# A change to a kernel

A Trainium2 kernel in raw Bass for eight cores. Each change is traced through the code before it is run; then its result is given, and at the end why.

## The inputs

The reference program's inputs, by name, type and shape, before any split over the cores:

~~~text
L0_attn_hidden_states: float32 [8, 2048, 2048]
L0_attn_Wq: float32 [2048, 2048]
L0_attn_Wk: float32 [2048, 2048]
L0_attn_Wv: float32 [2048, 2048]
L0_attn_Wo: float32 [2048, 2048]
L0_ffn_gate_w: float32 [32, 2048]
L0_ffn_Rg: float32 [128, 2048]
L0_ffn_Ru: float32 [128, 2048]
L0_ffn_Rd: float32 [128, 1408]
L0_ffn_Ug: float32 [32, 128, 128]
L0_ffn_Cg: float32 [32, 1408, 128]
L0_ffn_Uu: float32 [32, 128, 128]
L0_ffn_Cu: float32 [32, 1408, 128]
L0_ffn_Ud: float32 [32, 128, 128]
L0_ffn_Cd: float32 [32, 2048, 128]
L0_ffn_s_Rg: float32 [128, 2048]
L0_ffn_s_Ug: float32 [128, 128]
L0_ffn_s_Cg: float32 [2816, 128]
L0_ffn_s_Ru: float32 [128, 2048]
L0_ffn_s_Uu: float32 [128, 128]
L0_ffn_s_Cu: float32 [2816, 128]
L0_ffn_s_Rd: float32 [128, 2816]
L0_ffn_s_Ud: float32 [128, 128]
L0_ffn_s_Cd: float32 [2048, 128]
~~~

## The kernel

This version passes the check below. Parts that the changes do not touch are left out, as marked.

~~~python
import numpy as np
from contextlib import ExitStack
import concourse.bass as bass
import concourse.mybir as mybir
from concourse.bass_utils import run_bass_kernel_spmd
F32 = mybir.dt.float32
BF16 = mybir.dt.bfloat16
U32 = mybir.dt.uint32
AF = mybir.ActivationFunctionType
ALU = mybir.AluOpType
AX = mybir.AxisListType
B, S, H = 8, 2048, 2048
NH, HD = 32, 64
NHC = 16
E, I, R = 32, 1408, 128
NIC = 11
SI, NSC = 2816, 22
QT, NQT = 512, 4
EXPCAP = float(2 ** 30)
NT = 16
MT = 256
NM = 63
NLANE, PERLANE = 4, 16
XW = 260
XW2 = XW // 2
NOWHERE = 1 << 20
def _prep_inputs(ins):
    T = lambda a: np.ascontiguousarray(np.asarray(a).T.astype(np.float32, copy=False))
    d = {}
    d["WqT"] = T(ins["L0_attn_Wq"]); d["WkT"] = T(ins["L0_attn_Wk"])
    d["WvT"] = T(ins["L0_attn_Wv"]); d["WoT"] = T(ins["L0_attn_Wo"])
    d["rowT"] = np.ascontiguousarray(np.concatenate(
        [T(ins["L0_ffn_Rg"]), T(ins["L0_ffn_Ru"]), T(ins["L0_ffn_gate_w"])], axis=1))
    d["RdT"] = T(ins["L0_ffn_Rd"])
    tp = lambda a: np.transpose(np.asarray(a).astype(np.float32, copy=False), (0, 2, 1))
    d["U3T"] = np.ascontiguousarray(np.concatenate(
        [tp(ins["L0_ffn_Ug"]), tp(ins["L0_ffn_Uu"]), tp(ins["L0_ffn_Ud"])], axis=2)).reshape(E * R, 3 * R)
    d["CguT"] = np.ascontiguousarray(np.concatenate(
        [tp(ins["L0_ffn_Cg"]), tp(ins["L0_ffn_Cu"])], axis=2)).reshape(E * R, 2 * I)
    d["CdT"] = np.ascontiguousarray(tp(ins["L0_ffn_Cd"])).reshape(E * R, H)
    d["sRgT"] = T(ins["L0_ffn_s_Rg"]); d["sRuT"] = T(ins["L0_ffn_s_Ru"])
    d["sU3T"] = np.ascontiguousarray(np.concatenate(
        [T(ins["L0_ffn_s_Ug"]), T(ins["L0_ffn_s_Uu"]), T(ins["L0_ffn_s_Ud"])], axis=1))
    d["sCgT"] = T(ins["L0_ffn_s_Cg"]); d["sCuT"] = T(ins["L0_ffn_s_Cu"])
    d["sRdT"] = T(ins["L0_ffn_s_Rd"]); d["sCdT"] = T(ins["L0_ffn_s_Cd"])
    tri = np.tril(np.ones((128, 128), np.float32))
    d["c_trineg"] = -tri
    d["c_compneg"] = tri - 1.0
    d["c_before"] = np.triu(np.ones((128, 128), np.float32), 1)
    d["c_ones"] = np.ones((128, 128), np.float32)
    d["c_ident"] = np.eye(128, dtype=np.float32)
    key = 2 * np.arange(128)[:, None, None] + np.arange(2)[None, :, None]
    d["c_cap"] = np.where(key < np.arange(256)[None, None, :], EXPCAP, 0.0).astype(np.float32).reshape(128, 512)
    rows = lambda a: np.ascontiguousarray(np.broadcast_to(np.asarray(a, np.float32).reshape(1, -1), (128, np.size(a))))
    e = np.arange(E)
    d["c_iota"] = rows(e)
    d["c_tile"] = rows(np.arange(64))
    d["c_thr"] = rows(MT * np.arange(8))
    d["c_upto"] = rows((e[None, :] <= e[:, None]).astype(np.float32))
    p = np.arange(128)
    m = np.arange(NT)
    d["c_dst"] = np.ascontiguousarray((np.arange(4)[None, None, :] * S + m[None, :, None] * 128
                                       + p[:, None, None]).astype(np.float32).reshape(128, 64))
    col = np.zeros((128, 3), np.float32)
    col[:, 0] = p
    col[1:, 1] = E * R
    col[:, 2] = 4 * S + p
    d["c_col"] = col
    return d
DRAM_SHAPES = {
# ... lines 71 to 76 left out
    "c_ident": [128, 128], "c_cap": [128, 512], "c_iota": [128, E], "c_tile": [128, 64], "c_thr": [128, 8],
    "c_upto": [128, E * E], "c_dst": [128, 64], "c_col": [128, 3],
}
NCHUNK = 8
def attention_plan():
    groups = [(hp, qt, g, 256 if g == 2 * qt + 1 else 0)
              for hp in range(NHC) for qt in range(NQT) for g in range(2 * qt + 1, -1, -1)]
    per = len(groups) // NHC
    slots, done = {}, {}
    for hp in range(1, NHC):
        for n in range(4 * NCHUNK):
            c, part = divmod(n, 4)
            s = n * 55 // 32
            slots[(hp - 1) * per + s // 3, s % 3] = (hp, c, part)
            if part == 3:
                done[(hp - 1) * per + s // 3, s % 3] = hp * NCHUNK + c
    return groups, slots, done
GAP = 8
def feed_forward_plan():
# ... lines 96 to 99 left out
            t += GAP
        start[u] = t
        t += NSC if u[0] == "S" else 6
    end = t + 20
    at = {}
    def put(t, place, item):
        at.setdefault(t, {}).setdefault(place, []).append(item)
    for u in units:
# ... lines 108 to 130 left out
    first = start["M", 2]
    for n in range(64 * 16 // 4):
        put(first + n * 4 // 3, 4, ("V", n // 4, n % 4))
    order, ring = [("low", 0, 0, 0, p) for p in range(4)] + [("ranks",)], 0
    order += [("low", 1, 0, 1, p) for p in range(4)] + [("ring", 0, "zg", ("S", 0), 0), ("ring", 1, "zu", ("S", 0), 0)]
    ring = 2
    for t in range(end):
# ... lines 138 to 144 left out
def by_vector(kind, unit, i):
    if kind in ("x", "zd"):
        return True
    return kind == "y" and (i % 2 == 1 if unit[0] == "S" else i in (2, 6))
def build_program():
    nc = bass.Bass("TRN2", target_bir_lowering=False)
    dx = nc.dram_tensor("x", [S, H], F32, kind="ExternalInput").ap()
    dout = nc.dram_tensor("out", [S, H], F32, kind="ExternalOutput").ap()
    dr = {k: nc.dram_tensor(k, shp, F32, kind="ExternalInput").ap() for k, shp in DRAM_SHAPES.items()}
    d_xs = nc.dram_tensor("scr_slots", [64 * MT, XW2], U32, kind="Internal").ap()
    d_y = nc.dram_tensor("scr_y", [4 * S + 128, H], F32, kind="Internal").ap()
    d_v = nc.dram_tensor("scr_v", [S, H], BF16, kind="Internal").ap()
    zp0 = nc.alloc_psum_tensor("zp0", [128, 1024], F32)
    pL = nc.alloc_psum_tensor("pL", [128, 1024], F32)
    po = nc.alloc_psum_tensor("po", [128, 512], F32)
    pq = nc.alloc_psum_tensor("pq", [128, 512], F32)
    zp1 = nc.alloc_psum_tensor("zp1", [128, 1024], F32)
    bank = [zp0.ap()[:, 0:512], zp0.ap()[:, 512:1024], pL.ap()[:, 0:512], pL.ap()[:, 512:1024], po.ap(), pq.ap(),
            zp1.ap()[:, 0:512], zp1.ap()[:, 512:1024]]
# ... lines 164 to 167 left out
    G_BANK, U_BANK, V_BANK, D_BANK, RING = (0, 1), (2, 3), 4, 5, (6, 7)
    def sb(name, shape, dtype, scope=None):
        if scope is None:
            return nc.alloc_sbuf_tensor(name, shape, dtype)
        return scope.enter_context(nc.sbuf_tensor(name, shape, dtype))
    t_tri = sb("tri", [128, 128], BF16)
    t_comp = sb("comp", [128, 128], BF16)
    t_idb = sb("idb", [128, 128], BF16)
    t_cap = sb("cap", [128, 512], BF16)
    s_wo123 = ExitStack()
    t_wo = [None] + [sb(f"wo{i}", [128, NHC * QT], BF16, s_wo123) for i in range(1, 4)]
    s_wo123.close()
    s_x = ExitStack()
    t_xnF = sb("xnF", [128, NHC * S], BF16, s_x)
    s_ff = ExitStack()
    t_before = sb("before", [128, 128], BF16, s_ff)
# ... lines 184 to 187 left out
    t_dst = sb("dst", [128, 64], F32, s_ff)
# ... lines 189 to 193 left out
    t_w4 = sb("w4", [128, 64], F32, s_ff)
    t_pos = sb("pos", [128, 64], U32, s_ff)
    t_widx = sb("widx", [128, 64], U32, s_ff)
    t_rows = sb("rows", [128, NT * 2 * XW2], U32, s_ff)
    t_xt = [sb(f"xt{i}", [128, 2 * XW2], U32, s_ff) for i in range(6)]
    t_zin = sb("zin", [128, 512], BF16, s_ff)
    t_zz = [sb(f"zz{i}", [128, 1024], BF16, s_ff) for i in range(2)]
# ... lines 201 to 204 left out
    s_zr = ExitStack()
    t_zrow = [sb(f"zrow{i}", [128, 4 * XW2], U32, s_zr) for i in range(2)]
    s_zr.close()
    t_yst = [sb(f"yst{i}", [128, H], F32, s_ff) for i in range(2)]
    t_vst = [sb(f"vst{i}", [128, 512], BF16, s_ff) for i in range(3)]
    s_wv = ExitStack()
    t_wv = [sb(f"wv{i}", [128, NHC * 512], BF16, s_wv) for i in range(2)]
# ... lines 212 to 224 left out
    t_rw = sb("rw", [128, NHC * 288], BF16, s_p)
# ... lines 226 to 239 left out
    t_same = sb("same", [128, 64], F32, s_d)
# ... lines 241 to 244 left out
    t_sum = sb("sum", [128, 2 * NT], F32, s_d)
# ... lines 246 to 252 left out
    s_ff.close()
    s_at = ExitStack()
    t_oF = sb("oF", [128, NHC * S], BF16, s_at)
    t_wo[0] = sb("wo0", [128, NHC * QT], BF16, s_at)
    s_a2 = ExitStack()
    t_w = [sb(n, [128, NHC * 128], BF16, s_a2) for n in ("wq", "wk")]
    t_q = [sb(f"q{i}", [128, S], BF16, s_a2) for i in range(2)]
    t_k = [sb(f"k{i}", [128, S], BF16, s_a2) for i in range(2)]
    t_vtok = [sb(f"vtok{i}", [128, NHC * 128], BF16, s_a2) for i in range(2)]
    t_e = [[sb(f"e{i}{h}", [128, 2 * QT], BF16, s_a2) for h in "AB"] for i in range(3)]
    t_sp = [sb(f"sp{i}", [128, 2 * QT], BF16, s_a2) for i in range(3)]
    t_y = [sb(f"y{i}", [128, 2 * QT], BF16, s_a2) for i in range(2)]
    s_a2.close()
    t_ost = [sb(f"ost{i}", [128, H], F32, s_at) for i in range(3)]
    s_at.close()
    s_x.close()
    sem = nc.alloc_semaphore
    s_const = sem("const_loaded")
    s_rw = sem("row_weights_loaded")
    s_xl = [sem(f"x_loaded{i}") for i in range(3)]
    s_shw = sem("shared_weights_loaded")
    s_init = sem("slots_initialised")
    s_scat = [sem(f"rows_scattered{i}") for i in range(2)]
# ... lines 276 to 278 left out
    s_wcd = [sem(f"cd_loaded{i}") for i in range(NLANE)]
    s_wv = [sem(f"wv_loaded{i}") for i in range(2)]
    s_yst = [sem(f"y_stored{i}") for i in range(2)]
    s_ysc = [sem(f"y_scattered{i}") for i in range(2)]
    s_vst = [sem(f"v_stored{i}") for i in range(3)]
    s_w = [sem(f"w{n}_loaded") for n in "qk"]
    s_vt = [sem(f"vtok_loaded{i}") for i in range(2)]
# ... lines 286 to 288 left out
    s_zero = sem("zero_rows_ready")
# ... lines 290 to 320 left out
    s_dn = sem("down_filled")
    s_gud = sem("gu_used")
    s_rds = sem("rds_ready")
    s_vf = sem("v_filled")
    s_ve = sem("v_copied")
    s_pf = sem("chunk_filled")
    s_pe_ = sem("chunk_copied")
# ... lines 328 to 332 left out
    s_spu = sem("sp_used")
    s_tri = sem("suffix_ready")
# ... lines 335 to 338 left out
    s_of = sem("proj_filled")
    s_oev = sem("proj_copied_by_vector")
    s_oea = sem("proj_copied_by_scalar")
    NCONST = 12 * 16
    NSHARED = 8 * 16
    groups, slots, done = attention_plan()
    K = len(groups)
    PER = K // NHC
    start, order = feed_forward_plan()
    UNITS = [("S", tt) for tt in range(4)] + [("M", i) for i in range(NM)]
    NSTEP = {u: NSC if u[0] == "S" else 6 for u in UNITS}
    step0, n = {}, 0
    for u in UNITS:
        step0[u] = n
# ... lines 353 to 356 left out
    for item in order:
# ... lines 358 to 363 left out
    def evicted(n):
        who, before = ring[n]
        return (s_ringv, s_ringa)[who], before + 1
    def unit_before(u):
        i = UNITS.index(u)
        return UNITS[i - 1] if i else None
    def ordinal(u):
        return UNITS.index(u)
    def lane(i):
        return i % NLANE, i // NLANE
    def width(u, s):
        return 512 if u[0] == "S" or s < 5 else 256
    def ring_fill(pe, n):
        if n >= 2:
            pe.wait_ge(*evicted(n - 2))
    def feed_forward_done(eng):
        eng.wait_ge(s_ve, 64)
        eng.wait_ge(s_rds, len(UNITS))
        for n in (max(ring) - 1, max(ring)):
            eng.wait_ge(*evicted(n))
        for i in range(2):
            eng.wait_ge(s_yst[i], 16 * 8)
            eng.wait_ge(s_ysc[i], 16 * NM)
        for i in range(3):
            eng.wait_ge(s_vst[i], 16 * len(range(i, 64, 3)))
    def tensor_program(pe):
        pe.wait_ge(s_const, NCONST)
        for m in range(NT + 1):
            if m < NT:
                xn = t_xn[m % 2]
# ... lines 394 to 412 left out
                                   t_rw[:, hc * 288:(hc + 1) * 288],
                                   start=(hc == 0), stop=True, skip_group_check=(hc != 0))
                mm.then_inc(s_row, 1)
        pe.wait_ge(s_shw, NSHARED)
        for item in order:
            if item[0] == "low":
                _, n, tt, i, part = item
# ... lines 420 to 440 left out
            elif item[0] == "gate":
# ... lines 442 to 460 left out
                W = zg.shape[1]
# ... lines 462 to 474 left out
            elif item[0] == "down":
# ... lines 476 to 478 left out
                W = 512 if u[0] == "S" else 256
# ... lines 480 to 484 left out
                    first = s == 0 and c == 0
                    mm = pe.matmul(bank[D_BANK][:, 0:W], wd[:, (c0 + c) * 128:(c0 + c + 1) * 128],
                                   t_gu[n % 4][:, c * W:(c + 1) * W], start=first, stop=True, skip_group_check=not first)
                if s == NSTEP[u] - 1:
                    mm.then_inc(s_dn, 1)
                    pe.wait_ge(s_dn, o + 1)
                    pe.nop().then_inc(s_gud, 1)
                else:
                    mm.then_inc(s_gud, 1)
            elif item[0] == "ring":
                _, n, kind, u, i = item
                b = RING[n % 2]
# ... lines 497 to 516 left out
                elif kind == "zd":
                    pe.wait_ge(s_rds, o + 1)
                    ud = t_su3 if u[0] == "S" else t_u3[lane(u[1])[0]]
                    W = 512 if u[0] == "S" else 256
# ... lines 521 to 532 left out
            elif item[0] == "V":
# ... lines 534 to 544 left out
                                   start=(hc == 0), stop=True, skip_group_check=(hc != 0))
                if part == 3:
                    mm.then_inc(s_vf, 1)
        def piece(hp, c, part):
            n = hp * NCHUNK + c
            i, nt = divmod(c, 4)
            if part == 0:
                if n:
                    pe.wait_ge(s_pe_, n)
                if nt == 0:
                    pe.wait_ge(s_w[i], 16 * (hp + 1))
            for hc in range(4 * part, 4 * part + 4):
                mm = pe.matmul(bank[5], t_w[i][:, hc * 128:(hc + 1) * 128],
                               t_xnF[:, hc * S + nt * QT: hc * S + (nt + 1) * QT],
                               start=(hc == 0), stop=True, skip_group_check=(hc != 0))
            if part == 3:
                mm.then_inc(s_pf, 1)
        def z(k):
            hp, qt, g, c0 = groups[k]
            par = hp % 2
            if qt == 0 and g == 1:
                pe.wait_ge(s_pe_, NCHUNK * (hp + 1))
            if k:
                pe.wait_ge(s_eB, k)
            for ab in range(2):
                for hs in range(2):
                    p0 = 64 * hs
                    mm = pe.matmul(zpair[hs][:, 512 * ab + c0:512 * ab + QT],
                                   t_k[par][p0:p0 + 64, g * 256 + ab * 128:g * 256 + ab * 128 + 128],
                                   t_q[par][p0:p0 + 64, qt * QT + c0:(qt + 1) * QT], start=True, stop=True)
            mm.then_inc(s_z, 1)
        def suffix(k):
            hp, qt, g, c0 = groups[k]
            pe.wait_ge(s_n, k + 1)
            sp = t_sp[k % 3]
            for hs in range(2):
                mm = pe.matmul(bank_L[hs][:, c0:QT], t_tri[:], sp[:, 512 * hs + c0:512 * hs + QT],
                               start=c0 > 0, stop=True, skip_group_check=c0 == 0)
            mm.then_inc(s_tri, 1)
        def carry(k):
            hp, qt, g, c0 = groups[k]
            pe.wait_ge(s_y2, k + 1)
            sp = t_sp[k % 3]
            for hs in range(2):
                mm = pe.matmul(bank_L[hs][:, c0:QT], t_comp[:], sp[:, 512 * hs + c0:512 * hs + QT],
                               start=False, stop=True, skip_group_check=True)
            mm.then_inc(s_spu, 1)
        def out(k):
            hp, qt, g, c0 = groups[k]
            par, tile = hp % 2, hp * NQT + qt
            pe.wait_ge(s_att, k + 1)
            if qt == 0 and g == 1:
                pe.wait_ge(s_vt[par], 32 * (hp // 2 + 1))
            if g == 2 * qt + 1 and tile:
                pe.wait_ge(s_oc, tile)
            for hs in range(2):
                for ab in range(2):
                    v = t_vtok[par][:, g * 256 + ab * 128 + 64 * hs:g * 256 + ab * 128 + 64 * hs + 64]
                    fresh = c0 > 0 and ab == 0
                    mm = pe.matmul(bank[4][64 * hs:64 * hs + 64, c0:QT], v,
                                   t_e[k % 3][hs][:, 512 * ab + c0:512 * ab + QT],
                                   start=fresh, stop=True, skip_group_check=not fresh)
            mm.then_inc(s_o, 1)
        feed_forward_done(pe)
        for c in range(NCHUNK):
            for part in range(4):
                piece(0, c, part)
        z(0)
        for k in range(K + 1):
            if k + 1 < K:
# ... lines 615 to 622 left out
                out(k - 1)
            if k < K:
                suffix(k)
                if groups[k][2] == 0:
                    pe.wait_ge(s_tri, k + 1)
                    pe.nop().then_inc(s_spu, 1)
            if (k, 2) in slots:
                piece(*slots[k, 2])
        pe.wait_ge(s_oc, NHC * NQT)
# ... lines 632 to 643 left out
                               start=(hc == 0), stop=True, skip_group_check=(hc != 0))
            mm.then_inc(s_of, 1)
    def scalar_program(act):
        act.wait_ge(s_const, NCONST)
        for m in range(NT + 2):
            if m < NT:
                st = t_st[m % 2]
# ... lines 651 to 663 left out
            if m >= 2:
                r = m - 2
                act.wait_ge(s_rowv, r + 1)
                act.activation(t_rows[:].bitcast(BF16).rearrange("p (m k w) -> p m k w", m=NT, k=2)[:, r, :, 0:256],
                               bank[2 + r % 2][:, 0:256].unsqueeze(1).to_broadcast([128, 2, 256]),
                               AF.Copy).then_inc(s_rowa, 1)
        act.wait_ge(s_dl, 1)
        act.activation(t_ex[:], t_dl[:], AF.Exp).then_inc(s_ex, 1)
        for item in order:
            if item[0] == "low" and item[4] == 3:
                _, n, tt, i, part = item
                act.wait_ge(s_low, n + 1)
# ... lines 676 to 678 left out
            elif item[0] == "gate":
                _, t, u, s = item
                n = step0[u] + s
                W = width(u, s)
# ... lines 683 to 695 left out
                    act.activation(dst, bank[b], AF.Copy).then_inc(s_ringa, 1)
                else:
                    copy_y(act, u, i, b, s_ringa)
        def evict(n):
            hp, c = divmod(n, NCHUNK)
            act.wait_ge(s_pf, n + 1)
            if c < 4:
                act.activation(t_q[hp % 2][:, c * QT:(c + 1) * QT], bank[5], AF.Copy, scale=0.125).then_inc(s_pe_, 1)
            else:
                act.activation(t_k[hp % 2][:, (c - 4) * QT:(c - 3) * QT].rearrange("p (g t n) -> p g t n", g=2, t=2),
                               bank[5].rearrange("p (g n t) -> p g t n", g=2, t=2), AF.Copy).then_inc(s_pe_, 1)
        def e_of(k, hs):
            c0 = groups[k][3]
            act.wait_ge(s_z, k + 1)
            if k >= 3:
                act.wait_ge(s_o, k - 2)
            act.activation(t_e[k % 3][hs][:].rearrange("p (t q) -> p t q", t=2)[:, :, c0:],
                           zpair[hs].rearrange("p (t q) -> p t q", t=2)[:, :, c0:],
                           AF.Exp).then_inc((s_eA, s_eB)[hs], 1)
        def ln_of(k):
            c0 = groups[k][3]
            sp = t_sp[k % 3][:].rearrange("p (t q) -> p t q", t=2)[:, :, c0:]
            act.wait_ge(s_t, 2 * k + 2)
            act.activation(sp, sp, AF.Ln, bias=1.0).then_inc(s_n, 1)
        def y_of(k):
            c0 = groups[k][3]
            act.wait_ge(s_tri, k + 1)
            if k >= 2:
                act.wait_ge(s_att, k - 1)
            act.activation(t_y[k % 2][:].rearrange("p (t q) -> p t q", t=2)[:, :, c0:],
                           pair_L.rearrange("p (t q) -> p t q", t=2)[:, :, c0:], AF.Exp).then_inc(s_y2, 1)
        for c in range(NCHUNK):
            evict(c)
        e_of(0, 0)
        e_of(0, 1)
        for k in range(K):
# ... lines 732 to 743 left out
        for n in range(0, 64, 2):
# ... lines 745 to 748 left out
            act.activation(t_ost[tc % 3][:, ft * QT:(ft + 1) * QT], bank[n % 4], AF.Copy).then_inc(s_oea, 1)
    def y_rows(u, i):
        return 4 * u[1] + i // 4 if u[0] == "S" else 16 + 2 * u[1] + i // 4
    def y_stored(n):
        return (s_yst[n % 2], 16 * (n // 2 + 1)) if n < 16 else (s_ysc[n % 2], 16 * ((n - 16) // 2 + 1))
    def copy_y(eng, u, i, b, done_sem):
        n = y_rows(u, i)
        slot = n % 2
        if n >= 2:
            eng.wait_ge(*y_stored(n - 2))
        else:
            eng.wait_ge(s_init, 32 * 16)
        dst = t_yst[slot][:, (i % 4) * 512:(i % 4) * 512 + 512]
        if u[0] == "M":
            wt = t_xt[u[1] % 6][:].bitcast(F32)[:, (i // 4) * XW2 + 129:(i // 4) * XW2 + 130]
        if done_sem is s_ringa:
            if u[0] == "S":
                eng.activation(dst, bank[b], AF.Copy).then_inc(s_ringa, 1)
            else:
                eng.activation(dst, bank[b], AF.Copy, scale=wt).then_inc(s_ringa, 1)
        elif u[0] == "S":
            eng.tensor_copy(dst, bank[b]).then_inc(s_ringv, 1)
        else:
            eng.tensor_scalar(dst, bank[b], wt, None, op0=ALU.mult).then_inc(s_ringv, 1)
    def vector_program(v):
        n = 0
        v.wait_ge(s_const, NCONST)
        def stats(m, n):
            xb, st6, st = t_x[m % 3], t_st6[m % 2], t_st[m % 2]
            v.wait_ge(s_xl[m % 3], 16 * (m // 3 + 1))
            if m >= 2:
                v.wait_ge(s_norm, m - 1)
            for q in range(4):
                ins = v.bn_stats(st6[:, 6 * q:6 * q + 6], xb[:, q * 512:(q + 1) * 512])
            ins.then_inc(s_vec, 1); n += 1
            v.wait_ge(s_vec, n)
            v.bn_aggr(st[:, 0:2], st6[:]).then_inc(s_vec, 1); n += 1
            v.wait_ge(s_vec, n)
            v.tensor_scalar(st[:, 2:3], st[:, 1:2], 1e-5, None, op0=ALU.add).then_inc(s_var, 1)
            return n
# ... lines 789 to 809 left out
                            t_lg[:, r * E:(r + 1) * E]).then_inc(s_vec, 1); n += 1
        top3 = t_top[:].rearrange("p (m c) -> p m c", m=NT)
        mk = lambda a: a[:].rearrange("p (m k) -> p m k", m=NT)
        v.wait_ge(s_norm, NT)
        v.wait_ge(s_trB, NT)
        v.wait_ge(s_row, NT)
        v.wait_ge(s_vec, n)
# ... lines 817 to 872 left out
        v.wait_ge(s_vec, n)
        v.tensor_reduce(t_ej[:], big3(64, E), axis=AX.X, op=ALU.add).then_inc(s_vec, 1); n += 1
        v.wait_ge(s_vec, n)
        la = lambda a: a[:].rearrange("p (l r) -> p l r", l=NLANE)
        v.tensor_tensor(la(t_same)[:, :, 1:], la(t_ej)[:, :, 1:], la(t_ej)[:, :, 0:PERLANE - 1], op=ALU.is_equal)
        v.memset(la(t_same)[:, :, 0:1], 0.0)
        v.tensor_scalar(t_wi[:], t_ej[:], float(E - 1), float(R), op0=ALU.min, op1=ALU.mult).then_inc(s_vec, 1); n += 1
# ... lines 880 to 885 left out
        for item in order:
            if item[0] == "gate":
                _, t, u, s = item
                k = step0[u] + s
                W = width(u, s)
                v.wait_ge(s_g, k + 1)
                v.wait_ge(s_up, k + 1)
                if k >= 4:
                    v.wait_ge(s_gud, k - 3)
                v.tensor_tensor(t_gu[k % 4][:, 0:W], t_g[k % 4][:, 0:W], bank[U_BANK[k % 2]][:, 0:W],
                                op=ALU.mult).then_inc(s_gu, 1)
            elif item[0] == "down" and item[3] == NSTEP[item[2]] - 1:
                _, t, u, s = item
                o = ordinal(u)
                W = 512 if u[0] == "S" else 256
# ... lines 901 to 904 left out
            elif item[0] == "ring" and by_vector(*item[2:]):
# ... lines 906 to 913 left out
                elif kind == "zd":
                    W = 512 if u[0] == "S" else 256
# ... lines 916 to 927 left out
        def weigh(k, hs, n):
# ... lines 929 to 941 left out
            v.scalar_tensor_tensor(e[:, 1, c0:QT], e[:, 0, c0:QT], 1.0, e[:, 1, c0:QT],
                                   op0=ALU.add, op1=ALU.mult).then_inc(s_vec, 1); n += 1
            if k >= 3 and hs == 0:
                v.wait_ge(s_spu, k - 2)
            v.wait_ge(s_vec, n)
            v.tensor_tensor(t_sp[k % 3][:, 512 * hs + c0:512 * hs + QT], e[:, 0, c0:QT], e[:, 1, c0:QT],
                            op=ALU.add).then_inc(s_t, 1)
            return n
        def att(k):
            c0 = groups[k][3]
            v.wait_ge(s_y2, k + 1)
            for hs in range(2):
                e = t_e[k % 3][hs][:].rearrange("p (t q) -> p t q", t=2)[:, :, c0:]
                y = t_y[k % 2][:, 512 * hs + c0:512 * hs + QT].unsqueeze(1).to_broadcast([128, 2, QT - c0])
                ins = v.tensor_tensor(e, e, y, op=ALU.mult)
            ins.then_inc(s_att, 1)
        def close(k):
            hp, qt, g, c0 = groups[k]
            v.wait_ge(s_o, k + 1)
            v.tensor_copy(t_oF[:, hp * S + qt * QT: hp * S + (qt + 1) * QT], bank[4]).then_inc(s_oc, 1)
# ... lines 962 to 977 left out
            v.tensor_copy(t_ost[tc % 3][:, ft * QT:(ft + 1) * QT], bank[m % 4]).then_inc(s_oev, 1)
    def gpsimd_program(g):
        last_weight_row, last_slot, last_y_row = g.to_reg(E * R - 1), g.to_reg(64 * MT - 1), g.to_reg(4 * S + 127)
        for dst, src in ((t_tri, "c_trineg"), (t_comp, "c_compneg"), (t_idb, "c_ident"), (t_cap, "c_cap"),
                         (t_before, "c_before"), (t_ones, "c_ones"), (t_iota, "c_iota"), (t_tile, "c_tile"),
                         (t_thr, "c_thr"), (t_upto, "c_upto"), (t_dst, "c_dst"), (t_col, "c_col")):
            g.dma_start(dst[:], dr[src]).then_inc(s_const, 16)
        g.dma_start(t_rw[:].rearrange("p (c f) -> p c f", c=NHC),
                    dr["rowT"].rearrange("(c p) f -> p c f", c=NHC)).then_inc(s_rw, 16)
        for i in range(2):
            g.memset(t_zrow[i][:], 0).then_inc(s_zero, 1)
        g.wait_ge(s_zero, 2)
        for i in range(2):
            g.memset(t_zrow[i][:].rearrange("p (r w) -> p r w", r=4)[:, :, 128:129], NOWHERE).then_inc(s_zero, 1)
        g.wait_ge(s_zero, 4)
        g.wait_ge(s_const, NCONST)
        g.tensor_copy(t_zrow[0][:, 128:129], t_col[:, 2:3]).then_inc(s_zero, 1)
        for i, name in enumerate(("sRgT", "sRuT")):
            g.dma_start(t_srgu[i][:].rearrange("p (c f) -> p c f", c=NHC),
# ... lines 997 to 1005 left out
        def gather(dst, table, i, done_sem):
            la, r = lane(i)
            j = la * PERLANE + r
            g.indirect_dma_start(out=dst[la][:], out_offset=None, in_=dr[table],
                                 in_offset=bass.IndirectOffsetOnAxis(ap=t_widx[:, j:j + 1], axis=0),
                                 bounds_check=last_weight_row, oob_is_err=False).then_inc(done_sem[la], 16)
        def scatter(k, m):
            g.indirect_dma_start(out=d_xs, out_offset=bass.IndirectOffsetOnAxis(ap=t_pos[:, 4 * m + k:4 * m + k + 1], axis=0),
                                 in_=t_rows[:, (2 * m + k % 2) * XW2:(2 * m + k % 2 + 1) * XW2], in_offset=None,
                                 bounds_check=last_slot, oob_is_err=False).then_inc(s_scat[k % 2], 16)
# ... lines 1016 to 1039 left out
        for item in order:
# ... lines 1041 to 1051 left out
            if item[0] == "ring" and item[3][0] == "M" and item[2] == "y" and item[4] % 4 == 3:
                _, n, kind, u, i = item
                half = i // 4
                slot = y_rows(u, i) % 2
                for q in range(4 * half, 4 * half + 4):
                    g.wait_ge(*evicted(ring_at["y", u, q]))
                idx = t_xt[u[1] % 6][:, half * XW2 + 128:half * XW2 + 129]
# ... lines 1059 to 1063 left out
            if item[0] == "V" and item[2] == 3 and item[1] in (15, 31):
                g.wait_ge(s_vf, item[1] + 1)
                load_wv(g, item[1] // 16 + 2)
        feed_forward_done(g)
        passes = [dx] + [d_y[k * S:(k + 1) * S, :] for k in range(4)]
        nacc = 0
        for hp in range(NHC):
            for i, name in enumerate(("WqT", "WkT")):
                if hp:
                    g.wait_ge(s_pf, (hp - 1) * NCHUNK + 4 * i + 4)
                g.dma_start(t_w[i][:].rearrange("p (c f) -> p c f", c=NHC),
                            dr[name][:, hp * 128:(hp + 1) * 128].rearrange("(c p) f -> p c f", c=NHC)
                            ).then_inc(s_w[i], 16)
            for _ in range(5):
                a, r = divmod(nacc, NT)
                if r == 0 and a:
# ... lines 1080 to 1093 left out
            g.dma_start(dout[tc * 128:(tc + 1) * 128, :], t_ost[tc % 3][:], accum_op=ALU.add).then_inc(s_ost[tc % 3], 16)
        for i in range(3):
            g.wait_ge(s_ost[i], 16 * len(range(i, NT, 3)))
    def load_wv(g, ft):
        g.dma_start(t_wv[ft % 2][:].rearrange("p (c f) -> p c f", c=NHC),
                    dr["WvT"][:, ft * 512:(ft + 1) * 512].rearrange("(c p) f -> p c f", c=NHC)).then_inc(s_wv[ft % 2], 16)
    def load_wo(g, ft):
        g.dma_start(t_wo[ft][:].rearrange("p (c f) -> p c f", c=NHC),
                    dr["WoT"][:, ft * 512:(ft + 1) * 512].rearrange("(c p) f -> p c f", c=NHC)).then_inc(s_wo[ft], 16)
    def sync_program(sp):
        for m in range(NT):
            if m >= 3:
                sp.wait_ge(s_norm, m - 2)
            sp.dma_start(t_x[m % 3][:], dx[m * 128:(m + 1) * 128, :]).then_inc(s_xl[m % 3], 16)
        sp.wait_ge(s_zero, 5)
        for i in range(32):
            sp.dma_start(d_xs.rearrange("(p r) w -> p r w", p=128)[:, 4 * i:4 * i + 4, :],
                         t_zrow[0 if i == 0 else 1][:].rearrange("p (r w) -> p r w", r=4)).then_inc(s_init, 16)
        def load_slots(i):
            la, r = lane(i)
            j = la * PERLANE + r
            if i >= 6:
                for q in (3, 7):
                    sp.wait_ge(*y_stored(y_rows(("M", i - 6), q)))
            sp.dma_start(t_xt[i % 6][:].rearrange("p (h w) -> p h w", h=2),
                         d_xs[j * MT:(j + 1) * MT, :].rearrange("(h p) w -> p h w", h=2)).then_inc(s_xt[i % 6], 16)
        for item in order:
            if item[0] == "ring" and item[3][0] == "S" and item[2] == "y" and item[4] % 4 == 3:
                _, n, kind, u, i = item
                slot = y_rows(u, i) % 2
                for q in range(i - 3, i + 1):
                    sp.wait_ge(*evicted(ring_at["y", u, q]))
                r0 = u[1] * QT + (i // 4) * 128
                sp.dma_start(dout[r0:r0 + 128, :], t_yst[slot][:]).then_inc(s_yst[slot], 16)
# ... lines 1128 to 1142 left out
        for hp in range(NHC):
# ... lines 1144 to 1151 left out
        def _(e):
            tensor_program(e)
        @block.scalar
        def _(e):
            scalar_program(e)
        @block.vector
        def _(e):
            vector_program(e)
        @block.gpsimd
        def _(e):
            gpsimd_program(e)
        @block.sync
        def _(e):
            sync_program(e)
    return nc
def kernel(**inputs):
    x = np.asarray(inputs["L0_attn_hidden_states"], dtype=np.float32)
    host = _prep_inputs(inputs)
    nc = build_program()
    in_maps = []
    for c in range(8):
        m = {"x": np.ascontiguousarray(x[c])}
        m.update(host)
        in_maps.append(m)
    res_ = run_bass_kernel_spmd(nc, in_maps, core_ids=list(range(8)))
    return np.stack([res_.results[c]["out"] for c in range(8)], axis=0)
~~~

## The check

Each version is built for the chip and then run in the instruction-level simulator with its race detector on. The run must end, and the outputs must be finite and agree with the reference within bounds. A version can fail by a data race, a semaphore race, a deadlock, NaN or inf, wrong values, a read of memory that it has not written, or a refusal by the build. The simulator fills memory that was never written with NaN and refuses most reads of bytes that still belong to an earlier tile.

## Change 1, to the kernel above

~~~diff
--- before.py
+++ after.py
@@ -20,9 +20,10 @@
 NT = 16
 MT = 256
 NM = 63
-NLANE, PERLANE = 4, 16
-XW = 260
+NLANE, PERLANE = 3, 21
+XW = 288
 XW2 = XW // 2
+FF_BYTES = 69056
 NOWHERE = 1 << 20
 def _prep_inputs(ins):
     T = lambda a: np.ascontiguousarray(np.asarray(a).T.astype(np.float32, copy=False))
@@ -100,7 +101,7 @@
             t += GAP
         start[u] = t
         t += NSC if u[0] == "S" else 6
-    end = t + 20
+    end = t + 32
     at = {}
     def put(t, place, item):
         at.setdefault(t, {}).setdefault(place, []).append(item)
@@ -131,6 +132,8 @@
     first = start["M", 2]
     for n in range(64 * 16 // 4):
         put(first + n * 4 // 3, 4, ("V", n // 4, n % 4))
+    for n in range(32):
+        put(first + 256 * 4 // 3 + 1 + n, 4, ("first", n // 4, n % 4))
     order, ring = [("low", 0, 0, 0, p) for p in range(4)] + [("ranks",)], 0
     order += [("low", 1, 0, 1, p) for p in range(4)] + [("ring", 0, "zg", ("S", 0), 0), ("ring", 1, "zu", ("S", 0), 0)]
     ring = 2
@@ -194,6 +197,9 @@
     t_w4 = sb("w4", [128, 64], F32, s_ff)
     t_pos = sb("pos", [128, 64], U32, s_ff)
     t_widx = sb("widx", [128, 64], U32, s_ff)
+    s_r = ExitStack()
+    t_yst = [None, None] + [sb(f"yst{i}", [128, H], F32, s_r) for i in (2, 3)]
+    s_r.close()
     t_rows = sb("rows", [128, NT * 2 * XW2], U32, s_ff)
     t_xt = [sb(f"xt{i}", [128, 2 * XW2], U32, s_ff) for i in range(6)]
     t_zin = sb("zin", [128, 512], BF16, s_ff)
@@ -205,7 +211,7 @@
     s_zr = ExitStack()
     t_zrow = [sb(f"zrow{i}", [128, 4 * XW2], U32, s_zr) for i in range(2)]
     s_zr.close()
-    t_yst = [sb(f"yst{i}", [128, H], F32, s_ff) for i in range(2)]
+    t_yst[0:2] = [sb(f"yst{i}", [128, H], F32, s_ff) for i in range(2)]
     t_vst = [sb(f"vst{i}", [128, 512], BF16, s_ff) for i in range(3)]
     s_wv = ExitStack()
     t_wv = [sb(f"wv{i}", [128, NHC * 512], BF16, s_wv) for i in range(2)]
@@ -253,21 +259,25 @@
     s_ff.close()
     s_at = ExitStack()
     t_oF = sb("oF", [128, NHC * S], BF16, s_at)
-    t_wo[0] = sb("wo0", [128, NHC * QT], BF16, s_at)
     s_a2 = ExitStack()
+    sb("pad", [128, FF_BYTES // 2 - NHC * S], BF16, s_a2)
     t_w = [sb(n, [128, NHC * 128], BF16, s_a2) for n in ("wq", "wk")]
-    t_q = [sb(f"q{i}", [128, S], BF16, s_a2) for i in range(2)]
-    t_k = [sb(f"k{i}", [128, S], BF16, s_a2) for i in range(2)]
+    t_q = [sb("q0", [128, S], BF16, s_a2)]
+    t_k = [sb("k0", [128, S], BF16, s_a2)]
+    t_q += [sb("q1", [128, S], BF16, s_a2)]
+    t_k += [sb("k1", [128, S], BF16, s_a2)]
     t_vtok = [sb(f"vtok{i}", [128, NHC * 128], BF16, s_a2) for i in range(2)]
     t_e = [[sb(f"e{i}{h}", [128, 2 * QT], BF16, s_a2) for h in "AB"] for i in range(3)]
     t_sp = [sb(f"sp{i}", [128, 2 * QT], BF16, s_a2) for i in range(3)]
     t_y = [sb(f"y{i}", [128, 2 * QT], BF16, s_a2) for i in range(2)]
+    t_wo[0] = sb("wo0", [128, NHC * QT], BF16, s_a2)
     s_a2.close()
     t_ost = [sb(f"ost{i}", [128, H], F32, s_at) for i in range(3)]
     s_at.close()
     s_x.close()
     sem = nc.alloc_semaphore
     s_const = sem("const_loaded")
+    s_ident = sem("identity_loaded")
     s_rw = sem("row_weights_loaded")
     s_xl = [sem(f"x_loaded{i}") for i in range(3)]
     s_shw = sem("shared_weights_loaded")
@@ -279,7 +289,7 @@
     s_wcd = [sem(f"cd_loaded{i}") for i in range(NLANE)]
     s_wv = [sem(f"wv_loaded{i}") for i in range(2)]
     s_yst = [sem(f"y_stored{i}") for i in range(2)]
-    s_ysc = [sem(f"y_scattered{i}") for i in range(2)]
+    s_ysc = [sem(f"y_scattered{i}") for i in range(4)]
     s_vst = [sem(f"v_stored{i}") for i in range(3)]
     s_w = [sem(f"w{n}_loaded") for n in "qk"]
     s_vt = [sem(f"vtok_loaded{i}") for i in range(2)]
@@ -339,7 +349,7 @@
     s_of = sem("proj_filled")
     s_oev = sem("proj_copied_by_vector")
     s_oea = sem("proj_copied_by_scalar")
-    NCONST = 12 * 16
+    NCONST = 11 * 16
     NSHARED = 8 * 16
     groups, slots, done = attention_plan()
     K = len(groups)
@@ -364,9 +374,11 @@
     def evicted(n):
         who, before = ring[n]
         return (s_ringv, s_ringa)[who], before + 1
-    def unit_before(u):
-        i = UNITS.index(u)
-        return UNITS[i - 1] if i else None
+    def gu_read(n):
+        o = max(i for i, u in enumerate(UNITS) if step0[u] <= n)
+        if n == step0[UNITS[o]] + NSTEP[UNITS[o]] - 1:
+            return s_dn, o + 1
+        return s_gud, n + 1 - o
     def ordinal(u):
         return UNITS.index(u)
     def lane(i):
@@ -376,6 +388,10 @@
     def ring_fill(pe, n):
         if n >= 2:
             pe.wait_ge(*evicted(n - 2))
+    def sp_read(k):
+        if groups[k][2] == 0:
+            return s_tri, k + 1
+        return s_spu, k + 1 - sum(g[2] == 0 for g in groups[:k])
     def feed_forward_done(eng):
         eng.wait_ge(s_ve, 64)
         eng.wait_ge(s_rds, len(UNITS))
@@ -383,11 +399,12 @@
             eng.wait_ge(*evicted(n))
         for i in range(2):
             eng.wait_ge(s_yst[i], 16 * 8)
-            eng.wait_ge(s_ysc[i], 16 * NM)
+        for n in range(16 + 2 * NM - 4, 16 + 2 * NM):
+            eng.wait_ge(*y_stored(n))
         for i in range(3):
             eng.wait_ge(s_vst[i], 16 * len(range(i, 64, 3)))
     def tensor_program(pe):
-        pe.wait_ge(s_const, NCONST)
+        pe.wait_ge(s_ident, 16)
         for m in range(NT + 1):
             if m < NT:
                 xn = t_xn[m % 2]
@@ -413,6 +430,23 @@
                                    t_rw[:, hc * 288:(hc + 1) * 288],
                                    start=(hc == 0), stop=True, skip_group_check=(hc != 0))
                 mm.then_inc(s_row, 1)
+        def piece(hp, c, part):
+            n = hp * NCHUNK + c
+            i, nt = divmod(c, 4)
+            if part == 0:
+                if n:
+                    pe.wait_ge(s_pe_, n)
+                else:
+                    pe.wait_ge(s_ve, 64)
+                if nt == 0:
+                    pe.wait_ge(s_w[i], 16 * (hp + 1))
+            for hc in range(4 * part, 4 * part + 4):
+                mm = pe.matmul(bank[V_BANK] if hp == 0 else bank[5], t_w[i][:, hc * 128:(hc + 1) * 128],
+                               t_xnF[:, hc * S + nt * QT: hc * S + (nt + 1) * QT],
+                               start=(hc == 0), stop=True, skip_group_check=(hc != 0))
+            if part == 3:
+                mm.then_inc(s_pf, 1)
+        pe.wait_ge(s_const, NCONST)
         pe.wait_ge(s_shw, NSHARED)
         for item in order:
             if item[0] == "low":
@@ -485,12 +519,7 @@
                     first = s == 0 and c == 0
                     mm = pe.matmul(bank[D_BANK][:, 0:W], wd[:, (c0 + c) * 128:(c0 + c + 1) * 128],
                                    t_gu[n % 4][:, c * W:(c + 1) * W], start=first, stop=True, skip_group_check=not first)
-                if s == NSTEP[u] - 1:
-                    mm.then_inc(s_dn, 1)
-                    pe.wait_ge(s_dn, o + 1)
-                    pe.nop().then_inc(s_gud, 1)
-                else:
-                    mm.then_inc(s_gud, 1)
+                mm.then_inc(s_dn if s == NSTEP[u] - 1 else s_gud, 1)
             elif item[0] == "ring":
                 _, n, kind, u, i = item
                 b = RING[n % 2]
@@ -545,20 +574,8 @@
                                    start=(hc == 0), stop=True, skip_group_check=(hc != 0))
                 if part == 3:
                     mm.then_inc(s_vf, 1)
-        def piece(hp, c, part):
-            n = hp * NCHUNK + c
-            i, nt = divmod(c, 4)
-            if part == 0:
-                if n:
-                    pe.wait_ge(s_pe_, n)
-                if nt == 0:
-                    pe.wait_ge(s_w[i], 16 * (hp + 1))
-            for hc in range(4 * part, 4 * part + 4):
-                mm = pe.matmul(bank[5], t_w[i][:, hc * 128:(hc + 1) * 128],
-                               t_xnF[:, hc * S + nt * QT: hc * S + (nt + 1) * QT],
-                               start=(hc == 0), stop=True, skip_group_check=(hc != 0))
-            if part == 3:
-                mm.then_inc(s_pf, 1)
+            elif item[0] == "first":
+                piece(0, item[1], item[2])
         def z(k):
             hp, qt, g, c0 = groups[k]
             par = hp % 2
@@ -606,9 +623,6 @@
                                    start=fresh, stop=True, skip_group_check=not fresh)
             mm.then_inc(s_o, 1)
         feed_forward_done(pe)
-        for c in range(NCHUNK):
-            for part in range(4):
-                piece(0, c, part)
         z(0)
         for k in range(K + 1):
             if k + 1 < K:
@@ -623,9 +637,6 @@
                 out(k - 1)
             if k < K:
                 suffix(k)
-                if groups[k][2] == 0:
-                    pe.wait_ge(s_tri, k + 1)
-                    pe.nop().then_inc(s_spu, 1)
             if (k, 2) in slots:
                 piece(*slots[k, 2])
         pe.wait_ge(s_oc, NHC * NQT)
@@ -644,7 +655,6 @@
                                start=(hc == 0), stop=True, skip_group_check=(hc != 0))
             mm.then_inc(s_of, 1)
     def scalar_program(act):
-        act.wait_ge(s_const, NCONST)
         for m in range(NT + 2):
             if m < NT:
                 st = t_st[m % 2]
@@ -669,6 +679,14 @@
                                AF.Copy).then_inc(s_rowa, 1)
         act.wait_ge(s_dl, 1)
         act.activation(t_ex[:], t_dl[:], AF.Exp).then_inc(s_ex, 1)
+        def evict(n):
+            hp, c = divmod(n, NCHUNK)
+            act.wait_ge(s_pf, n + 1)
+            if c < 4:
+                act.activation(t_q[hp % 2][:, c * QT:(c + 1) * QT], bank[V_BANK if hp == 0 else 5], AF.Copy, scale=0.125).then_inc(s_pe_, 1)
+            else:
+                act.activation(t_k[hp % 2][:, (c - 4) * QT:(c - 3) * QT].rearrange("p (g t n) -> p g t n", g=2, t=2),
+                               bank[V_BANK if hp == 0 else 5].rearrange("p (g n t) -> p g t n", g=2, t=2), AF.Copy).then_inc(s_pe_, 1)
         for item in order:
             if item[0] == "low" and item[4] == 3:
                 _, n, tt, i, part = item
@@ -696,14 +714,8 @@
                     act.activation(dst, bank[b], AF.Copy).then_inc(s_ringa, 1)
                 else:
                     copy_y(act, u, i, b, s_ringa)
-        def evict(n):
-            hp, c = divmod(n, NCHUNK)
-            act.wait_ge(s_pf, n + 1)
-            if c < 4:
-                act.activation(t_q[hp % 2][:, c * QT:(c + 1) * QT], bank[5], AF.Copy, scale=0.125).then_inc(s_pe_, 1)
-            else:
-                act.activation(t_k[hp % 2][:, (c - 4) * QT:(c - 3) * QT].rearrange("p (g t n) -> p g t n", g=2, t=2),
-                               bank[5].rearrange("p (g n t) -> p g t n", g=2, t=2), AF.Copy).then_inc(s_pe_, 1)
+            elif item[0] == "first" and item[2] == 3:
+                evict(item[1])
         def e_of(k, hs):
             c0 = groups[k][3]
             act.wait_ge(s_z, k + 1)
@@ -724,8 +736,6 @@
                 act.wait_ge(s_att, k - 1)
             act.activation(t_y[k % 2][:].rearrange("p (t q) -> p t q", t=2)[:, :, c0:],
                            pair_L.rearrange("p (t q) -> p t q", t=2)[:, :, c0:], AF.Exp).then_inc(s_y2, 1)
-        for c in range(NCHUNK):
-            evict(c)
         e_of(0, 0)
         e_of(0, 1)
         for k in range(K):
@@ -749,15 +759,23 @@
             act.activation(t_ost[tc % 3][:, ft * QT:(ft + 1) * QT], bank[n % 4], AF.Copy).then_inc(s_oea, 1)
     def y_rows(u, i):
         return 4 * u[1] + i // 4 if u[0] == "S" else 16 + 2 * u[1] + i // 4
+    def y_buffer(n):
+        return n % 2 if n < 16 else n % 4
     def y_stored(n):
-        return (s_yst[n % 2], 16 * (n // 2 + 1)) if n < 16 else (s_ysc[n % 2], 16 * ((n - 16) // 2 + 1))
+        return (s_yst[n % 2], 16 * (n // 2 + 1)) if n < 16 else (s_ysc[n % 4], 16 * ((n - 16) // 4 + 1))
+    def y_before(n):
+        before = [k for k in range(n) if y_buffer(k) == y_buffer(n)]
+        return before[-1] if before else None
     def copy_y(eng, u, i, b, done_sem):
         n = y_rows(u, i)
-        slot = n % 2
-        if n >= 2:
-            eng.wait_ge(*y_stored(n - 2))
+        slot = y_buffer(n)
+        if y_before(n) is not None:
+            eng.wait_ge(*y_stored(y_before(n)))
+        elif n < 2:
+            eng.wait_ge(s_init, 32 * 16)
         else:
-            eng.wait_ge(s_init, 32 * 16)
+            for k in range(2):
+                eng.wait_ge(s_scat[k], 16 * 2 * NT)
         dst = t_yst[slot][:, (i % 4) * 512:(i % 4) * 512 + 512]
         if u[0] == "M":
             wt = t_xt[u[1] % 6][:].bitcast(F32)[:, (i // 4) * XW2 + 129:(i // 4) * XW2 + 130]
@@ -772,7 +790,6 @@
             eng.tensor_scalar(dst, bank[b], wt, None, op0=ALU.mult).then_inc(s_ringv, 1)
     def vector_program(v):
         n = 0
-        v.wait_ge(s_const, NCONST)
         def stats(m, n):
             xb, st6, st = t_x[m % 3], t_st6[m % 2], t_st[m % 2]
             v.wait_ge(s_xl[m % 3], 16 * (m // 3 + 1))
@@ -810,6 +827,7 @@
                             t_lg[:, r * E:(r + 1) * E]).then_inc(s_vec, 1); n += 1
         top3 = t_top[:].rearrange("p (m c) -> p m c", m=NT)
         mk = lambda a: a[:].rearrange("p (m k) -> p m k", m=NT)
+        v.wait_ge(s_const, NCONST)
         v.wait_ge(s_norm, NT)
         v.wait_ge(s_trB, NT)
         v.wait_ge(s_row, NT)
@@ -873,7 +891,8 @@
         v.wait_ge(s_vec, n)
         v.tensor_reduce(t_ej[:], big3(64, E), axis=AX.X, op=ALU.add).then_inc(s_vec, 1); n += 1
         v.wait_ge(s_vec, n)
-        la = lambda a: a[:].rearrange("p (l r) -> p l r", l=NLANE)
+        la = lambda a: a[:, 0:NM].rearrange("p (l r) -> p l r", l=NLANE)
+        v.memset(t_same[:, NM:64], 0.0)
         v.tensor_tensor(la(t_same)[:, :, 1:], la(t_ej)[:, :, 1:], la(t_ej)[:, :, 0:PERLANE - 1], op=ALU.is_equal)
         v.memset(la(t_same)[:, :, 0:1], 0.0)
         v.tensor_scalar(t_wi[:], t_ej[:], float(E - 1), float(R), op0=ALU.min, op1=ALU.mult).then_inc(s_vec, 1); n += 1
@@ -891,7 +910,7 @@
                 v.wait_ge(s_g, k + 1)
                 v.wait_ge(s_up, k + 1)
                 if k >= 4:
-                    v.wait_ge(s_gud, k - 3)
+                    v.wait_ge(*gu_read(k - 4))
                 v.tensor_tensor(t_gu[k % 4][:, 0:W], t_g[k % 4][:, 0:W], bank[U_BANK[k % 2]][:, 0:W],
                                 op=ALU.mult).then_inc(s_gu, 1)
             elif item[0] == "down" and item[3] == NSTEP[item[2]] - 1:
@@ -942,7 +961,7 @@
             v.scalar_tensor_tensor(e[:, 1, c0:QT], e[:, 0, c0:QT], 1.0, e[:, 1, c0:QT],
                                    op0=ALU.add, op1=ALU.mult).then_inc(s_vec, 1); n += 1
             if k >= 3 and hs == 0:
-                v.wait_ge(s_spu, k - 2)
+                v.wait_ge(*sp_read(k - 3))
             v.wait_ge(s_vec, n)
             v.tensor_tensor(t_sp[k % 3][:, 512 * hs + c0:512 * hs + QT], e[:, 0, c0:QT], e[:, 1, c0:QT],
                             op=ALU.add).then_inc(s_t, 1)
@@ -978,18 +997,20 @@
             v.tensor_copy(t_ost[tc % 3][:, ft * QT:(ft + 1) * QT], bank[m % 4]).then_inc(s_oev, 1)
     def gpsimd_program(g):
         last_weight_row, last_slot, last_y_row = g.to_reg(E * R - 1), g.to_reg(64 * MT - 1), g.to_reg(4 * S + 127)
-        for dst, src in ((t_tri, "c_trineg"), (t_comp, "c_compneg"), (t_idb, "c_ident"), (t_cap, "c_cap"),
+        g.dma_start(t_idb[:], dr["c_ident"]).then_inc(s_ident, 16)
+        g.dma_start(t_rw[:].rearrange("p (c f) -> p c f", c=NHC),
+                    dr["rowT"].rearrange("(c p) f -> p c f", c=NHC)).then_inc(s_rw, 16)
+        for dst, src in ((t_tri, "c_trineg"), (t_comp, "c_compneg"), (t_cap, "c_cap"),
                          (t_before, "c_before"), (t_ones, "c_ones"), (t_iota, "c_iota"), (t_tile, "c_tile"),
                          (t_thr, "c_thr"), (t_upto, "c_upto"), (t_dst, "c_dst"), (t_col, "c_col")):
             g.dma_start(dst[:], dr[src]).then_inc(s_const, 16)
-        g.dma_start(t_rw[:].rearrange("p (c f) -> p c f", c=NHC),
-                    dr["rowT"].rearrange("(c p) f -> p c f", c=NHC)).then_inc(s_rw, 16)
+        g.memset(t_rows[:].rearrange("p (r w) -> p r w", w=XW2)[:, :, 130:XW2], 0).then_inc(s_zero, 1)
         for i in range(2):
             g.memset(t_zrow[i][:], 0).then_inc(s_zero, 1)
-        g.wait_ge(s_zero, 2)
+        g.wait_ge(s_zero, 3)
         for i in range(2):
             g.memset(t_zrow[i][:].rearrange("p (r w) -> p r w", r=4)[:, :, 128:129], NOWHERE).then_inc(s_zero, 1)
-        g.wait_ge(s_zero, 4)
+        g.wait_ge(s_zero, 5)
         g.wait_ge(s_const, NCONST)
         g.tensor_copy(t_zrow[0][:, 128:129], t_col[:, 2:3]).then_inc(s_zero, 1)
         for i, name in enumerate(("sRgT", "sRuT")):
@@ -1052,7 +1073,7 @@
             if item[0] == "ring" and item[3][0] == "M" and item[2] == "y" and item[4] % 4 == 3:
                 _, n, kind, u, i = item
                 half = i // 4
-                slot = y_rows(u, i) % 2
+                slot = y_buffer(y_rows(u, i))
                 for q in range(4 * half, 4 * half + 4):
                     g.wait_ge(*evicted(ring_at["y", u, q]))
                 idx = t_xt[u[1] % 6][:, half * XW2 + 128:half * XW2 + 129]
@@ -1064,16 +1085,17 @@
             if item[0] == "V" and item[2] == 3 and item[1] in (15, 31):
                 g.wait_ge(s_vf, item[1] + 1)
                 load_wv(g, item[1] // 16 + 2)
+            if item[0] == "V" and item[2] == 3 and item[1] == 47:
+                g.wait_ge(s_vf, 48)
+                for i in range(2):
+                    load_qk(g, 0, i)
         feed_forward_done(g)
         passes = [dx] + [d_y[k * S:(k + 1) * S, :] for k in range(4)]
         nacc = 0
         for hp in range(NHC):
-            for i, name in enumerate(("WqT", "WkT")):
-                if hp:
-                    g.wait_ge(s_pf, (hp - 1) * NCHUNK + 4 * i + 4)
-                g.dma_start(t_w[i][:].rearrange("p (c f) -> p c f", c=NHC),
-                            dr[name][:, hp * 128:(hp + 1) * 128].rearrange("(c p) f -> p c f", c=NHC)
-                            ).then_inc(s_w[i], 16)
+            for i in range(2 if hp else 0):
+                g.wait_ge(s_pf, (hp - 1) * NCHUNK + 4 * i + 4)
+                load_qk(g, hp, i)
             for _ in range(5):
                 a, r = divmod(nacc, NT)
                 if r == 0 and a:
@@ -1094,6 +1116,10 @@
             g.dma_start(dout[tc * 128:(tc + 1) * 128, :], t_ost[tc % 3][:], accum_op=ALU.add).then_inc(s_ost[tc % 3], 16)
         for i in range(3):
             g.wait_ge(s_ost[i], 16 * len(range(i, NT, 3)))
+    def load_qk(g, hp, i):
+        g.dma_start(t_w[i][:].rearrange("p (c f) -> p c f", c=NHC),
+                    dr[("WqT", "WkT")[i]][:, hp * 128:(hp + 1) * 128].rearrange("(c p) f -> p c f", c=NHC)
+                    ).then_inc(s_w[i], 16)
     def load_wv(g, ft):
         g.dma_start(t_wv[ft % 2][:].rearrange("p (c f) -> p c f", c=NHC),
                     dr["WvT"][:, ft * 512:(ft + 1) * 512].rearrange("(c p) f -> p c f", c=NHC)).then_inc(s_wv[ft % 2], 16)
@@ -1105,7 +1131,7 @@
             if m >= 3:
                 sp.wait_ge(s_norm, m - 2)
             sp.dma_start(t_x[m % 3][:], dx[m * 128:(m + 1) * 128, :]).then_inc(s_xl[m % 3], 16)
-        sp.wait_ge(s_zero, 5)
+        sp.wait_ge(s_zero, 6)
         for i in range(32):
             sp.dma_start(d_xs.rearrange("(p r) w -> p r w", p=128)[:, 4 * i:4 * i + 4, :],
                          t_zrow[0 if i == 0 else 1][:].rearrange("p (r w) -> p r w", r=4)).then_inc(s_init, 16)
@@ -1120,7 +1146,7 @@
         for item in order:
             if item[0] == "ring" and item[3][0] == "S" and item[2] == "y" and item[4] % 4 == 3:
                 _, n, kind, u, i = item
-                slot = y_rows(u, i) % 2
+                slot = y_buffer(y_rows(u, i))
                 for q in range(i - 3, i + 1):
                     sp.wait_ge(*evicted(ring_at["y", u, q]))
                 r0 = u[1] * QT + (i // 4) * 128
~~~

### Trace

1. Hunks in order.
 - NLANE/PERLANE become 3/21, XW becomes 288 (XW2 144), and FF_BYTES is new.
 - `end` grows by 12, and 32 `("first", c, part)` items are added.
 - yst2 and yst3 are allocated in scope `s_r` at the address where `t_rows` then begins.
 - The attention scope gains `pad`, the order becomes q0,k0,q1,k1, and wo0 moves behind `t_y`.
 - `s_ident` is new, `s_ysc` has four members, NCONST is 11*16.
 - `gu_read` and `sp_read` replace the PE nops that raised `s_gud` and `s_spu`.
 - hp 0 projections move into the feed-forward loop on V_BANK (bank 4).
 - Start-up waits on `s_const` move or go; `s_zero` gains one increment.
 - `y_buffer`, `y_before`, `load_qk` are new; `la` covers 63 columns.

2. Constants. The loop now has tri, comp, cap, before, ones, iota, tile, thr, upto, dst, col: 11 DMAs, so 176 is exactly NCONST. The identity has its own semaphore, and PE waits `s_ident, 16` before its transposes and `s_const` before `order`. The vector engine waits `s_const` just after its row loop. Scalar's printed early work reads banks and `t_dl`, which vector produces after that wait. Its lines 651 to 663 are left out. No printed constant is read early.

3. `s_zero`. The increments are 1 (rows padding), 2 (zrow zeroed), 2 (NOWHERE), 1 (column copy). The waits are 3, 5, and 6 on sync. All increments come from one engine and each wait equals the total issued so far, so only those increments can meet it. The padding memset covers columns 130..143 of each row. Scalar writes bf16 0..255, which is columns 0..127. These are disjoint bytes, and the gpsimd wait at 3 orders the memset before any scatter.

4. Row width. `t_rows` is 16*2*144 u32; the view "p (m k w)" gives w=288 and writes 0:256. A scatter moves 144 words into 144-word slots, and zrow holds 4*144. All 144 words are initialised in zrow and, given columns 128 and 129 filled in unseen lines, in rows.

5. Lanes. Unit 0 has j=0, unit 31 is lane 1, r=10, j=31, unit 62 is lane 2, r=20, j=62. `la` splits 63 as 3x21; the comparison shapes are 20 against 20. Column 63 of `t_same` gets its own memset, so the later whole-array use has data. The gather placement and lane-release waits are in left-out lines, so nothing is concluded from them.

6. Can yst2/yst3 overwrite rows still being scattered? They need 16384 bytes and `t_rows` has 32*144*4 = 18432, so they lie inside it. First use is n=18 and n=19: `y_before` is None and n>=2, so both copy engines wait `s_scat[k] >= 512`. Each k%2 receives 2 scatters for 16 m, which is 32*16 = 512, the full count. Full DMA counts mean the data has moved.

7. Y buffers. n=16 waits for row 14 (`s_yst[0]` 128), n=17 for row 15, n=20 for row 16 (`s_ysc[0]` 16). Row 141 waits for row 137: (137-16)//4+1 = 31 on `s_ysc[1]`. The last four rows, 138..141, use buffers 2,3,0,1 with counts 31,31,32,32. Totals are 126 = 32+32+31+31. At most one scatter per buffer is in flight, so counts on one semaphore cannot be filled by another DMA. The scatter's own increment is in left-out lines.

8. zrow aliases yst0 by 4608 bytes; n=0 and n=1 still wait `s_init` at 512.

9. `gu_read`. For unit S0 with 22 steps, n=0 gives `s_gud` 1 and n=20 gives 21. n=21 is final, so `s_dn` 1. n=22 has o=1 and gives 22: 21 nonfinal plus one. Later units follow the same subtraction. PE increments exactly one of the two per step, on the last matmul, whose completion follows earlier matmuls since they complete in program order. The removed PE wait on its own `s_dn` protected only the nop; the bank-5 fill wait is in left-out lines.

10. `sp_read`. Groups for hp 0 start with g=1,0, then 3,2,1,0. k=0 gives `s_spu` 1; k=1 gives `s_tri` 2; k=2 gives 3-1 = 2. Carries happen at k=0,2,3,4, so count 2 is carry(2). This presumes carry is skipped at g=0, as the removed nop implies.
 Did the removed PE wait also guard `bank_L`? For a new tile, iteration k+1 runs `out(k)` before `suffix(k+1)`; out waits `s_att, k+1`, and att waits `s_y2, k+1`, so the scalar read of L is over. The guard stands elsewhere.

11. Early hp 0 projections. V items end at first+340; "first" items run from first+342 to first+373. M2..M62 is 61*6 = 366 steps, so `end` is at least first+398 and all 32 are emitted, provided the unseen emission treats place 4 alike for both kinds.
 Piece 0 waits `s_ve, 64`; later ones wait `s_pe_, n`. Bank 4 is therefore free of V copies and of scalar reads at each refill. Down keeps bank 5. Scalar's evict picks the same bank by hp. `out(0)` writes bank 4 only after z(0) waited `s_pe_ >= 8`. For hp 1, bank 5 is reached after `feed_forward_done(pe)`, which includes `s_rds` for every unit.

12. Does the order deadlock? gpsimd loads wq/wk at V 47 after `s_vf, 48`, and PE reaches V 47 from items earlier in the same order. Scalar evict(c) waits for piece c, which PE issues without needing later scalar items. The cycle does not form. `load_qk` for hp 1 waits `s_pf` 4 and 8, after hp 0's reads of each weight.

13. Addresses. pad is 34528-32768 = 1760 elements, 3520 bytes, so wq starts at feed-forward offset 69056. wq, wk, q0, k0 total 4*4096 = 16384, exactly one `t_wv`. If 69056 is where wv0 begins, they sit on wv0, whose last reader is V tile 47 (ft 2), covered by `s_vf, 48`; q1,k1,vtok0,vtok1 sit on wv1, used only after the feed-forward end.
 Is 69056 right? Visible sizes up to `t_vst`: 256 (before) + 256 (dst) + 768 (w4, pos, widx) + 18432 + 6912 + 1024 + 4096 + 16384 + 3072 = 51200. The hidden allocations would need 17856, plausible but not summable here.

14. wo0 and space. wo0 starts at 65536+3520+8192+16384+8192+12288+6144+4096 = 124352 and ends at 140736. With xnF 65536 and tri, comp, idb, cap 1792, the total is 208064. The Trainium skill gives about 208 KiB usable, so about 4,800 bytes remain. `t_ost` overlays weights, q, k, and PE waits `s_oc` for all 64 tiles before projecting.

15. Weighing. No printed line leads to a failure. The riskiest new access is the wq/wk load and q0/k0 eviction over wv0 during V tiles 48..63; `g.wait_ge(s_vf, 48)` closes it if FF_BYTES matches the hidden layout. Remaining doubt lies in that constant, in three-lane gather order, and in unseen users of `s_gud`. The forecast is a pass.

Verdict before the run: it passes the check (chance of passing: 80 in 100).

### Result

The version passed the check. It also gave the right result on a Trainium2 chip.

## Why change 1 passed

A near version read memory that it had not written, or went out of bounds:

~~~text
RuntimeError: Attempt to read data for sbuf tensor rows (id: 30) accessed memory that's partially uninitialized
~~~

From that version to this one:

~~~diff
--- before.py
+++ after.py
@@ -1005,10 +1005,11 @@
                          (t_thr, "c_thr"), (t_upto, "c_upto"), (t_dst, "c_dst"), (t_col, "c_col")):
             g.dma_start(dst[:], dr[src]).then_inc(s_const, 16)
+        g.memset(t_rows[:].rearrange("p (r w) -> p r w", w=XW2)[:, :, 130:XW2], 0).then_inc(s_zero, 1)
         for i in range(2):
             g.memset(t_zrow[i][:], 0).then_inc(s_zero, 1)
-        g.wait_ge(s_zero, 2)
+        g.wait_ge(s_zero, 3)
         for i in range(2):
             g.memset(t_zrow[i][:].rearrange("p (r w) -> p r w", r=4)[:, :, 128:129], NOWHERE).then_inc(s_zero, 1)
-        g.wait_ge(s_zero, 4)
+        g.wait_ge(s_zero, 5)
         g.wait_ge(s_const, NCONST)
         g.tensor_copy(t_zrow[0][:, 128:129], t_col[:, 2:3]).then_inc(s_zero, 1)
@@ -1131,5 +1132,5 @@
                 sp.wait_ge(s_norm, m - 2)
             sp.dma_start(t_x[m % 3][:], dx[m * 128:(m + 1) * 128, :]).then_inc(s_xl[m % 3], 16)
-        sp.wait_ge(s_zero, 5)
+        sp.wait_ge(s_zero, 6)
         for i in range(32):
             sp.dma_start(d_xs.rearrange("(p r) w -> p r w", p=128)[:, 4 * i:4 * i + 4, :],
~~~

The change raises `XW` from 260 to 288, so `XW2` goes from 130 to 144 words. `scatter` sends a whole slot from `t_rows`, `(2 * m + k % 2) * XW2` up to the next multiple. The printed writer, scalar's copy, fills 256 bf16 values, which are words 0 to 127. Words 128 and 129 have writers in left-out lines. Words 130 to 143 are new padding in each of the 32 slots.

`g.memset(t_rows[:].rearrange("p (r w) -> p r w", w=XW2)[:, :, 130:XW2], 0)` writes them. `g.wait_ge(s_zero, 3)` waits for it, and for both `t_zrow` memsets, before gpsimd goes on.

The near version lacks that memset. Its run stopped on `rows` with "partially uninitialized". The message names the tensor but not the reading instruction; the reader is likely the first scatter. The deciding rule comes from the check and the message: in the simulator, a DMA may not read SBUF bytes that were never written. The kernel before the change ended each slot at word 129 and had no padding.

The extra increment also moves later counts. `s_zero` now totals 1 + 2 + 2 + 1 = 6. Sync must wait for 6, since 5 can be reached before gpsimd's `tensor_copy` into `t_zrow[0]` finishes; that variant was not run.

The trace in hindsight. The forecast was right. Steps 3 and 4 decided it: they set words 130 to 143 beside words 0 to 127, found the memset and its wait, and recounted `s_zero` as 3, 5 and 6.

One detail of the trace is false: step 15 places the `q0`/`k0` eviction during V tiles 48 to 63. Piece 0 first waits `s_ve, 64`, as step 11 says, so the eviction comes after all the V tiles, and only the `wq`/`wk` load can run beside tiles 48 to 63. The forecast does not turn on it.

Step 4 took words 128 and 129 from left-out lines. Step 5 left gather placement open, step 10 presumed that carry is skipped at `g == 0`, step 11 presumed the emission order, and step 13 could not sum 17856 hidden bytes towards `FF_BYTES`. The pass settles these for the simulator, and the chip run gave the right result. Step 15 ranked the `wq`/`wk` overlay as the riskiest place; the near run broke at the row padding.

To carry over. When a row is widened beyond what its writers fill and a DMA still moves the whole row, find the instruction that writes the added words and the wait that puts it before the DMA. If that write raises a shared semaphore, recount every wait on it.
